# A change to a kernel

A Trainium2 kernel in raw Bass. Each change is traced through the code before it is run; then its result is given, and at the end why.

## The inputs

From the reference program:

~~~python
kernel_name = 'mk_adj_preln_d1_adj_r2_6f2ef9'
~~~

The reference program's inputs, by name, type and shape:

~~~text
x: float32 [16, 512, 384]
adj: float32 [16, 512, 512]
L0_gnn_Wl: float32 [2, 384, 384]
L0_gnn_bl: float32 [2, 384]
L0_gnn_Ws: float32 [2, 384, 384]
L0_gnn_bs: float32 [2, 384]
L0_gnn_Wr: float32 [2, 384, 384]
L0_gnn_br: float32 [2, 384]
L0_gnn_ln_w: float32 [2, 384]
L0_gnn_ln_b: float32 [2, 384]
~~~

## The kernel

This version passes the check below. Parts that the changes do not touch are left out, as marked.

~~~python
from contextlib import ExitStack
import concourse.bass as bass
from concourse import mybir
F32 = mybir.dt.float32
F32R = mybir.dt.float32r
# ... lines 6 to 12 stand in the diff
    assert pairs > 2
    TILES = n_rows // P
    KB = dim // P
    EXT = dim + 2
    LINE = 64
    HW_ROW = -(-EXT * 4 // LINE) * (LINE // 4)
    scale = 1.0 / float(dim) ** 0.5
    STEPS = 2 * layers
    assert (TILES, layers) == (4, 2)
# ... lines 22 to 30 stand in the diff
    SCORED = [slice(0, 3), slice(1, 4), slice(2, 4), slice(0, 4, 3)]
    OFF_BLOCKS = [slice(1, 3), slice(2, 4), slice(3, 4), slice(0, 1)]
# ... lines 33 to 35 left out
    EIGHT = (8, 8, 8, 8)
    FOUR = (4, 4, 4, 4)
    THREE = (3, 3, 3, 3)
    ONE = (1, 1, 1, 1)
    N_P = (12, 12, 12, 12)
    N_E = (0, 0, 4, 4)
    N_M = (0, 0, 1, 1)
    N_Z = (4, 4, 0, 0)
    N_HT = (0, 3, 3, 0)
# ... lines 45 to 47 left out
    LEAD_T = KB
    ctx = ExitStack()
    with ctx:
        def sb(name, shape, dt=F32):
            return ctx.enter_context(nc.sbuf_tensor(name, shape, dt))
        def sem(name):
            return ctx.enter_context(nc.semaphore(name))
        w_hi = sb("w_hi", [P, layers, KB, 3 * dim], F32R)
        w_lo = sb("w_lo", [P, layers, KB, 3 * dim], F32R)
        ht_hi = sb("ht_hi", [P, 2, KB, n_rows], F32R)
        ht_lo = sb("ht_lo", [P, 2, KB, n_rows], F32R)
        et_hi = sb("et_hi", [P, TILES, n_rows], F32R)
        et_lo = sb("et_lo", [P, TILES, n_rows], F32R)
        hw_hi = sb("hw_hi", [P, TILES, 2, HW_ROW], F32R)
        hw_lo = sb("hw_lo", [P, TILES, 2, dim], F32R)
        dg = sb("dg", [P, 2, 2, 2, P], F32R)
        e_sb = sb("e_sb", [P, TILES, n_rows])
        adj_sb = [sb(f"adj_{g}", [P, TILES, n_rows]) for g in "ab"]
        x_sb = [sb(f"x_{g}", [P, TILES, dim]) for g in "ab"]
        x_norm = sb("x_norm", [P, TILES, dim])
# ... lines 68 to 74 stand in the diff
        ident = sb("ident", [P, P])
        tri = sb("tri", [P, 2, P])
        diag_junk = sb("diag_junk", [P, TILES, P])
        hs = sb("hs", [P, TILES, EXT])
        minus_half = sb("minus_half", [P, TILES])
# ... lines 80 to 87 left out
        mv = sb("mv", [P, TILES, 2])
        var_eps = sb("var_eps", [P, TILES])
# ... lines 90 to 103 stand in the diff
        max_done = sem("max_done")
        exp_done = sem("exp_done")
# ... lines 106 to 110 left out
        p_ready = sem("p_ready")
        p_freed = sem("p_freed")
# ... lines 113 to 116 left out
        t_ready = sem("t_ready")
        c_ready = sem("c_ready")
        c_freed = sem("c_freed")
        hw_hi_done = sem("hw_hi_done")
        hw_lo_done = sem("hw_lo_done")
        ht_f32_done = sem("ht_f32_done")
        ht_hi_done = sem("ht_hi_done")
        ht_lo_done = sem("ht_lo_done")
        x_stats_done = sem("x_stats_done")
        x_rstd_done = sem("x_rstd_done")
        x_shift_done = sem("x_shift_done")
        x_norm_act_done = sem("x_norm_act_done")
# ... lines 129 to 137 left out
        z_done = sem("z_done")
        centred = sem("centred")
        affine_done = sem("affine_done")
# ... lines 141 to 146 stand in the diff
        vec_loaded = sem("vec_loaded")
        col_loaded = sem("col_loaded")
# ... lines 149 to 151 left out
        w_lo1_done = sem("w_lo1_done")
# ... lines 153 to 155 left out
        XS = 2 * TILES + 1
        X_ACT = 2
        def at(it, s, count, per):
            return it * sum(per) + (sum(per[:s]) + count)
        def place(it, s, unit):
            return it * len(ALL_UNITS) + sum(len(ORDERS[r]) for r in range(s)) + ORDERS[s].index(unit)
        def bank(it, s, *unit):
            return rot_ps[place(it, s, unit) % ROT]
# ... lines 164 to 167 left out
                body(it, it == 0, it == pairs - 1)
        def blocks(columns, which):
# ... lines 170 to 180 stand in the diff
            def load_w(c):
                layer, kb = chunks[c]
                sp.dma_start(w_stages[c], w_t[layer, kb * P:(kb + 1) * P, :]).then_inc(w_loaded[c], 16)
            def load_bias(layer):
# ... lines 185 to 190 stand in the diff
                load_w(c)
# ... lines 192 to 223 stand in the diff
                    if not last:
                        sp.dma_start(x_sb[g][:, :, :], rows(x, it * 2 + (2 + g))).then_inc(x_loaded[g], 16)
            all_pairs(pair)
            sp.wait_ge(out_stored, 16 * (n_graphs * TILES + 1))
        @block.tensor
        def _(pe):
            def products(dst, pairs_of_operands, first=True, last=True):
                n = len(pairs_of_operands)
                for m, (a_hi, a_lo, b_hi, b_lo) in enumerate(pairs_of_operands):
                    pe.matmul(dst, a_hi, b_hi, start=first and m == 0, stop=False)
                    pe.matmul(dst[:, 0:b_lo.shape[1]], a_hi, b_lo, start=False, stop=False)
                    done = pe.matmul(dst, a_lo, b_hi, start=False, stop=last and m == n - 1)
                return done
            pe.wait_ge(zeros_done, 1)
            for _ in range(5):
                pe.matmul(rot_ps[0][:, :], diag_junk[:, 0, :], flat(diag_junk, 0, n_rows), start=True, stop=True)
            pe.wait_ge(consts, 8)
            pe.wait_ge(x_norm_dve_done, TILES - X_ACT)
            pe.wait_ge(x_norm_act_done, X_ACT)
            for db in range(KB):
# ... lines 244 to 246 left out
                done.then_inc(t_ready, 1)
            def step(it, s, first, last):
                final = last and s == STEPS - 1
                cur, layer = s % 2, s // 2
                a_t = [ht_hi[:, cur], ht_lo[:, cur]]
                def wait_bank(*unit):
# ... lines 253 to 256 left out
                    if before[0] == "P":
                        pe.wait_ge(p_freed, at(turn, r, p_count(*before[1:]), N_P))
                    elif before[0] == "T":
                        pe.wait_ge(ht_lo_done, LEAD_T + at(turn, r, before[1] + 1, THREE))
                    else:
                        pe.wait_ge(m_copied, at(turn, r, 1, N_M))
                def scores(t):
                    pe.wait_ge(c_freed, at(it, s, t + 1, FOUR) - TILES)
                    lo, hi = t * P, (t + 1) * P
                    which = SCORED[t]
                    products(blocks(u_ps[t][:, :], which),
                             [(a_t[0][:, kb, lo:hi], a_t[1][:, kb, lo:hi],
                               blocks(a_t[0][:, kb, :], which), blocks(a_t[1][:, kb, :], which))
                              for kb in range(KB)]).then_inc(u_raw, 1)
                def project(t, n):
                    wait_bank("P", t, n)
                    lo, hi = t * P, (t + 1) * P
                    cols = slice(n * dim, (n + 1) * dim)
                    products(bank(it, s, "P", t, n)[:, 0:dim],
                             [(a_t[0][:, kb, lo:hi], a_t[1][:, kb, lo:hi],
                               w_hi[:, layer, kb, cols], w_lo[:, layer, kb, cols])
                              for kb in range(KB)]).then_inc(p_ready, 1)
                def mirror(t):
                    pe.wait_ge(off_copied, at(it, s, (4, 2, 3, 4)[t], N_OFF))
                    for column, source in MIRRORED[t]:
                        done = pe.transpose(u_ps[t][:, column * P:(column + 1) * P],
# ... lines 283 to 293 stand in the diff
                    wait_bank("M")
                    for t in range(TILES):
                        done = pe.transpose(bank(it, s, "M")[:, t * P:(t + 1) * P],
                                            neg_max[:, t:t + 1].to_broadcast([P, P]), ident[:, :])
                    done.then_inc(m_ready, 1)
                def attend(i):
                    dst = u_ps[i][:, 0:EXT]
                    lo, hi = i * P, (i + 1) * P
                    for m, j in enumerate(j for j in range(TILES) if j != i):
                        if i == 0:
                            pe.wait_ge(et_lo_done, at(it, s, j + 1, FOUR))
                            pe.wait_ge(hw_lo_done, at(it, s, 2 * j + 2, EIGHT))
                        n = int(j < i)
                        products(dst, [(et_hi[:, j, lo:hi], et_lo[:, j, lo:hi],
                                        hw_hi[:, j, n, 0:EXT], hw_lo[:, j, n, :])], first=m == 0, last=False)
                    pe.wait_ge(dg_done, at(it, s, 2 * (i + 1), N_DG))
                    products(dst, [(dg[:, i % 2, 0, n, :], dg[:, i % 2, 1, n, :],
                                    hw_hi[:, i, n, 0:EXT], hw_lo[:, i, n, :])
                                   for n in range(2)], first=False).then_inc(c_ready, 1)
                def first_scores():
                    for kb in range(KB):
                        pe.wait_ge(ht_lo_done, kb + 1)
                        for t in range(TILES):
                            lo, hi, which = t * P, (t + 1) * P, SCORED[t]
                            done = products(blocks(u_ps[t][:, :], which),
                                            [(a_t[0][:, kb, lo:hi], a_t[1][:, kb, lo:hi],
                                              blocks(a_t[0][:, kb, :], which), blocks(a_t[1][:, kb, :], which))],
                                            first=kb == 0, last=kb == KB - 1)
                            if kb == KB - 1:
                                done.then_inc(u_raw, 1)
                if first and s == 0:
                    first_scores()
                else:
                    pe.wait_ge(ht_lo_done, LEAD_T + at(it, s, 0, THREE))
                    for t in range(TILES):
                        scores(t)
                if first and s == 0:
                    pe.wait_ge(w_lo0_done, KB)
                if first and s == 2:
                    pe.wait_ge(w_lo1_done, KB)
# ... lines 334 to 337 left out
                for what in ORDERS[s][2:]:
                    if what[0] == "P":
# ... lines 340 to 370 stand in the diff
                act.activation(ht_hi[:, 0, db, :], rot_ps[(db - KB) % ROT][:, :], ACT.Relu).then_inc(ht_hi_done, 1)
            for c in range(1, KB):
                round_w(c)
            def step(it, s, first, last):
                final = last and s == STEPS - 1
                layer = s // 2
                def copy_off(t):
# ... lines 378 to 380 left out
                    act.activation(u_off[:, OFF_AT[t] * P:OFF_AT[t] * P + width],
                                   u_ps[t][:, first_block * P:first_block * P + width],
                                   ACT.Copy).then_inc(off_copied, 1)
                def exp(t):
                    if layer == 0:
                        act.wait_ge(u_full, at(it, s, MIRROR_ORDER.index(t) + 1, FOUR))
                        act.activation(u_ps[t][:, :], u_ps[t][:, :], ACT.Exp, scale=scale,
# ... lines 388 to 391 left out
                def row_sum(t):
                    act.wait_ge(max_done, at(it, s, t + 1, N_E))
                    act.activation(e_sb[:, t, :], u_ps[t][:, :], ACT.Exp, bias=neg_max[:, t:t + 1],
                                   scale=scale, accum_out=z_sum[:, s % 2, t:t + 1]).then_inc(row_sum_done, 1)
                def copy_max():
                    act.wait_ge(m_ready, at(it, s, 1, N_M))
                    act.activation(m_rows, bank(it, s, "M")[:, :], ACT.Copy).then_inc(m_copied, 1)
                def round_proj(t):
                    for n in range(2):
                        act.wait_ge(p_freed, at(it, s, p_count(t, n), N_P))
                        act.activation(hw_hi[:, t, n, 0:dim], proj[:, t % 2, n, :], ACT.Copy).then_inc(hw_hi_done, 1)
                def round_e(i):
                    act.wait_ge(masked, at(it, s, i + 1, FOUR))
                    act.activation(et_hi[:, i, :], e_sb[:, i, :], ACT.Copy).then_inc(et_hi_done, 1)
                def normalise(before):
                    act.wait_ge(shift_done, at(it, before, 1, N_SHIFT))
                    if before == 0:
                        act.wait_ge(out_stored, it * 128 + 16)
# ... lines 410 to 421 stand in the diff
                                   scale=gamma_t[:, db:db + 1]).then_inc(ht_f32_done, 1)
                    act.wait_ge(ht_f32_done, at(it, s, db + 1, N_HT))
                    act.activation(ht_hi[:, parity, db, :], ht_f32[:, db, :], ACT.Copy).then_inc(ht_hi_done, 1)
# ... lines 425 to 428 left out
                if layer == 0:
# ... lines 430 to 434 left out
                    round_e(0)
                    round_e(1)
# ... lines 437 to 444 stand in the diff
                    round_proj(0)
                    copy_max()
                    exp(0)
                    exp(1)
                    round_proj(1)
                    exp(2)
# ... lines 451 to 474 stand in the diff
                    round_w(KB + 2)
            all_pairs(lambda it, first, last: [step(it, s, first, last) for s in range(STEPS)])
        @block.vector
# ... lines 478 to 505 stand in the diff
                                         in1=ht_hi[:, 0, db, :].bitcast(F32), op0=ALU.max,
                                         op1=ALU.subtract).then_inc(ht_lo_done, 1)
            for c in range(1, KB):
                dve.wait_ge(w_hi_done, c + 1)
                dve.tensor_tensor(w_lo[:, 0, c, :], w_stages[c], w_hi[:, 0, c, :].bitcast(F32),
                                  ALU.subtract).then_inc(w_lo0_done, 1)
            dve.wait_ge(w_lo0_done, KB)
            dve.wait_ge(zeros_done, 1)
            dve.wait_ge(consts, 6)
# ... lines 515 to 522 stand in the diff
                                      accum_out=neg_max[:, t:t + 1]).then_inc(max_done, 1)
                def mask(t):
# ... lines 525 to 527 left out
                    dve.tensor_tensor(e_sb[:, t, :], u_ps[t][:, :], adj_sb[g][:, t, :],
                                      ALU.mult).then_inc(masked, 1)
                def e_low(i):
                    dve.wait_ge(et_hi_done, at(it, s, i + 1, FOUR))
                    dve.tensor_tensor(et_lo[:, i, :], e_sb[:, i, :], et_hi[:, i, :].bitcast(F32),
                                      ALU.subtract).then_inc(et_lo_done, 1)
                def shift_scores(t):
# ... lines 535 to 537 left out
                    dve.scalar_tensor_tensor(out=u_ps[t][:, :], in0=u_ps[t][:, :], scalar=scale, in1=m_rows,
                                             op0=ALU.mult, op1=ALU.add).then_inc(shifted, 1)
                def diagonal(t):
                    dve.wait_ge(masked, at(it, s, t + 1, FOUR))
                    dve.scalar_tensor_tensor(out=diag_junk[:, t, :], in0=e_sb[:, t, t * P:(t + 1) * P],
                                             scalar=1.0, in1=ident[:, :], op0=ALU.mult, op1=ALU.mult,
                                             accum_out=e_diag[:, t:t + 1]).then_inc(diag_done, 1)
                def evacuate(t, n):
                    if first and s in (0, 2) and (t, n) == (0, 0):
                        dve.wait_ge(bias_loaded[layer], 48)
                    dve.wait_ge(p_ready, at(it, s, p_count(t, n), N_P))
                    if n == 2:
                        if t == 0 and s in (1, 2):
                            dve.wait_ge(z_done, at(it, s, 0, N_Z))
                        dst = hs[:, t, 0:dim]
                    else:
                        if t >= 2:
                            dve.wait_ge(hw_lo_done, at(it, s, 2 * t + (n - 3), EIGHT))
                        dst = proj[:, t % 2, n, :]
                    dve.tensor_tensor(dst, bank(it, s, "P", t, n)[:, 0:dim], bias[:, layer, n, :],
                                      ALU.add).then_inc(p_freed, 1)
                def h_low(db):
# ... lines 560 to 571 stand in the diff
                    dve.wait_ge(den_done, at(it, s, nth, ONE))
                    dve.scalar_tensor_tensor(out=den_eps[:, cols], in0=den[:, cols], scalar=1e-12,
                                             in1=den[:, cols], op0=ALU.mult, op1=ALU.mult).then_inc(den_eps_done, 1)
                def variance(cols, nth, aggregated):
                    dve.wait_ge(den_eps_done, at(it, s, nth, ONE))
                    dve.wait_ge(aggr_done, at(it, s, aggregated, FOUR))
                    dve.tensor_tensor(var_eps[:, cols], mv[:, cols, 1], den_eps[:, cols], ALU.add).then_inc(var_done, 1)
                def centre(i):
                    if i == 0 and s == 3:
                        dve.wait_ge(out_stored, it * 128 + 16 * (1 + TILES))
                    if i == 0 and first and s == 2:
                        dve.wait_ge(vec_loaded, 32)
                    dve.scalar_tensor_tensor(out=z[:, i, :], in0=hs[:, i, 0:dim], scalar=mv[:, i, 0:1],
                                             in1=gamma[:, :], op0=ALU.subtract,
                                             op1=ALU.mult).then_inc(centred, 1)
                def affine(t):
                    dve.wait_ge(centred, at(it, s, t + 1, N_E))
                    dve.scalar_tensor_tensor(out=z[:, t, :], in0=z[:, t, :], scalar=rstd[:, t:t + 1],
                                             in1=beta[:, :], op0=ALU.mult,
                                             op1=ALU.add).then_inc(affine_done, 1)
                def add_x(t):
                    if t == 0:
                        dve.wait_ge(x_loaded[g], it * 16 + 16)
                    dve.wait_ge(affine_done, at(it, s, t + 1, N_E))
                    dve.scalar_tensor_tensor(out=z[:, t, :], in0=z[:, t, :], scalar=0.0,
                                             in1=x_sb[g][:, t, :], op0=ALU.max,
                                             op1=ALU.add).then_inc(final_done, 1)
                def finish(i):
                    if i == 0:
                        dve.wait_ge(diag_done, at(it, s, TILES, FOUR))
                        dve.wait_ge(ones_done, at(it, s, 1, ONE))
                    else:
                        dve.wait_ge(stats_done, at(it, s, i, FOUR))
                    dve.wait_ge(c_ready, at(it, s, i + 1, FOUR))
                    dve.scalar_tensor_tensor(out=hs[:, i, 0:dim + 1], in0=hs[:, i, 0:dim + 1],
                                             scalar=e_diag[:, i:i + 1], in1=u_ps[i][:, 0:dim + 1], op0=ALU.mult,
                                             op1=ALU.add).then_inc(c_freed, 1)
                    if i > 0 and not final:
                        aggregate(i - 1)
                    dve.wait_ge(c_freed, at(it, s, i + 1, FOUR))
# ... lines 612 to 617 stand in the diff
                    evacuate(0, 1)
                    mask(1)
                    mask(2)
                    evacuate(1, 0)
# ... lines 622 to 641 stand in the diff
                        row_max(t)
                    evacuate(0, 1)
                    evacuate(1, 0)
                    evacuate(1, 1)
                    shift_scores(0)
                    shift_scores(1)
                    evacuate(2, 0)
                    shift_scores(2)
                    shift_scores(3)
                    mask(0)
# ... lines 652 to 671 stand in the diff
                    evacuate(1, 2)
                    evacuate(2, 2)
                    e_low(3)
# ... lines 675 to 686 stand in the diff
                        dve.wait_ge(stats_done, at(it, s, i + 1, FOUR))
                        aggregate(i)
# ... lines 689 to 698 left out
                for i in range(TILES):
                    finish(i)
# ... lines 701 to 718 stand in the diff
                                             op0=ALU.mult, op1=ALU.mult).then_inc(shift_done, 1)
                    return
# ... lines 721 to 723 left out
                for t in range(TILES):
                    affine(t)
# ... lines 726 to 733 stand in the diff
            pool.memset(ident[:, :], 0.0).then_inc(consts, 1)
            pool.memset(tri[:, :, :], 1.0).then_inc(consts, 1)
            pool.memset(minus_half[:, :], -0.5).then_inc(consts, 1)
            pool.wait_ge(consts, 3)
            pool.affine_select(out=ident[:, :], in_=ident[:, :], compare_op=ALU.not_equal, fill=1.0,
                               base=0, pattern=[[-1, P]], channel_multiplier=1).then_inc(consts, 1)
            pool.affine_select(out=tri[:, 0, :], in_=tri[:, 0, :], compare_op=ALU.is_gt, fill=0.0,
                               base=0, pattern=[[-1, P]], channel_multiplier=1).then_inc(consts, 1)
# ... lines 742 to 753 stand in the diff
            def split_w(c):
                pool.wait_ge(w_hi_done, c + 1)
                pool.tensor_tensor(w_lo[:, 1, c - KB, :], w_stages[c], w_hi[:, 1, c - KB, :].bitcast(F32),
                                   ALU.subtract).then_inc(w_lo1_done, 1)
            def step(it, s, first, last):
                final = last and s == STEPS - 1
                def set_ones():
                    pool.memset(hs[:, :, dim:EXT], 1.0).then_inc(ones_done, 1)
                def proj_low(t):
                    for n in range(2):
                        pool.wait_ge(hw_hi_done, at(it, s, 2 * t + (n + 1), EIGHT))
                        pool.tensor_tensor(hw_lo[:, t, n, :], proj[:, t % 2, n, :],
                                           hw_hi[:, t, n, 0:dim].bitcast(F32), ALU.subtract).then_inc(hw_lo_done, 1)
                def triangles(i):
                    if i >= 2:
                        pool.wait_ge(c_ready, at(it, s, i - 1, FOUR))
                    for part, src in enumerate((et_hi, et_lo)):
# ... lines 771 to 774 left out
                        block_t = src[:, i, i * P:(i + 1) * P].bitcast(F32)
                        pool.tensor_tensor(dg[:, i % 2, part, :, :], block_t.unsqueeze(1).to_broadcast([P, 2, P]),
                                           tri[:, :, :], ALU.mult).then_inc(dg_done, 1)
                def rstd_of(cols, nth):
                    pool.wait_ge(var_done, at(it, s, nth, ONE))
                    pool.tensor_tensor(rstd[:, cols], var_eps[:, cols], minus_half[:, cols],
# ... lines 781 to 795 stand in the diff
                    proj_low(3)
                    triangles(0)
                    triangles(1)
                if first and s == 1:
                    split_w(KB + 1)
                def close_tile(i):
                    cols = slice(i, i + 1)
                    pool.wait_ge(c_freed, at(it, s, i + 1, FOUR))
                    pool.tensor_scalar(den[:, cols], z_sum[:, s % 2, cols], 1e-10, hs[:, i, dim:dim + 1],
                                       ALU.mult, ALU.add).then_inc(den_done, 1)
                    pool.wait_ge(den_done, at(it, s, i + 1, ONE))
                    pool.tensor_scalar(den_eps[:, cols], den[:, cols], 1e-12, den[:, cols],
                                       ALU.mult, ALU.mult).then_inc(den_eps_done, 1)
                    pool.wait_ge(den_eps_done, at(it, s, i + 1, ONE))
                    pool.wait_ge(aggr_done, at(it, s, i + 1, FOUR))
                    pool.tensor_tensor(var_eps[:, cols], mv[:, cols, 1], den_eps[:, cols], ALU.add).then_inc(var_done, 1)
                    rstd_of(cols, i + 1)
                if final:
# ... lines 814 to 821 left out
                if first and s == 0:
                    split_w(KB)
# ... lines 824 to 831 stand in the diff
    import concourse.bacc as bacc
# ... lines 833 to 839 stand in the diff
        "ln_w0_t": np.transpose(np.reshape(L0_gnn_ln_w[0], (-1, P))),
        "ln_b0_t": np.transpose(np.reshape(L0_gnn_ln_b[0], (-1, P))),
    }
    arrays, args = {}, {}
    for name, value in data.items():
        a = np.ascontiguousarray(value)
        arrays[f"{name}_dram"] = a
        args[name] = nc.dram_tensor(f"{name}_dram", a.shape, mybir.dt.from_np(a.dtype), kind="ExternalInput").ap()
    args["out"] = nc.dram_tensor("out_dram", x.shape, F32, kind="ExternalOutput").ap()
    build_digcn(nc, **args)
    result = run_bass_kernel_spmd(nc, [arrays], core_ids=[0])
    return result.results[0]["out_dram"]
~~~

## The check

Each version is built for the chip and then run in the instruction-level simulator with its race detector on. The run must end, and the outputs must be finite and agree with the reference within bounds. A version can fail by a data race, a semaphore race, a deadlock, NaN or inf, wrong values, a read of memory that it has not written, or a refusal by the build. The simulator fills memory that was never written with NaN and refuses most reads of bytes that still belong to an earlier tile.

## Change 1, to the kernel above

~~~diff
--- before.py
+++ after.py
@@ -6,7 +6,7 @@
 ALU = mybir.AluOpType
 ACT = mybir.ActivationFunctionType
 P = 128
-def build_digcn(nc, x, adj_t, w_t, bl, bs, br, ln_w, ln_b, ln_w0_t, ln_b0_t, out):
+def build_digcn(nc, x, x_t, adj_t, w_t, bl, bs, br, ln_w, ln_b, ln_w0_t, ln_b0_t, out):
     n_graphs, n_rows, dim = x.shape
     layers = w_t.shape[0]
     pairs = n_graphs // 2
@@ -22,9 +22,9 @@
     PROJ = [(t, n) for t in range(TILES) for n in range(2)]
     SELF = [(t, 2) for t in range(TILES)]
     TURN = [("T", db) for db in range(KB)]
-    UNITS_0 = [("P", *p) for p in PROJ + SELF] + TURN
-    UNITS_1 = [("P", *p) for p in PROJ[:4]] + [("M",)] + [("P", *p) for p in PROJ[4:] + SELF] + TURN
-    ORDERS = [UNITS_0, UNITS_0, UNITS_1, UNITS_1]
+    UNITS_0 = [("P", *p) for p in PROJ + SELF]
+    UNITS_1 = [("P", *p) for p in PROJ[:4]] + [("M",)] + [("P", *p) for p in PROJ[4:] + SELF]
+    ORDERS = [UNITS_0, UNITS_0 + TURN, UNITS_1 + TURN, UNITS_1]
     P_ORDER = PROJ + SELF
     ROT = 4
     ALL_UNITS = [(s, u) for s in range(STEPS) for u in ORDERS[s]]
@@ -68,7 +68,7 @@
         z = sb("z", [P, TILES, dim])
         proj = sb("proj", [P, 2, 2, dim])
         u_off = sb("u_off", [P, 6 * P])
-        w_stage = sb("w_stage", [P, 3 * dim])
+        xt_sb = sb("xt_sb", [P, KB, n_rows])
         bias = sb("bias", [P, layers, 3, dim])
         gamma = sb("gamma", [P, dim])
         beta = sb("beta", [P, dim])
@@ -90,14 +90,16 @@
         rstd = sb("rstd", [P, TILES])
         shift = sb("shift", [P, TILES])
         x_stats = sb("x_stats", [P, TILES, 6])
-        x_mv = sb("x_mv", [P, TILES, 2])
+        x_mv = sb("x_mv", [P, 2, 2, TILES])
         x_var_eps = sb("x_var_eps", [P, TILES])
-        x_rstd = sb("x_rstd", [P, TILES])
         x_shift = sb("x_shift", [P, TILES])
         u_ps = [ctx.enter_context(nc.psum_tensor(f"u_ps{t}", [P, n_rows], F32)) for t in range(TILES)]
         rot_ps = [ctx.enter_context(nc.psum_tensor(f"rot_ps{t}", [P, n_rows], F32)) for t in range(ROT)]
+        rows_dram = nc.dram_tensor("rows_dram", [2, 2 * n_rows], F32, kind="Internal").ap()
+        mean_b = x_norm[:, :, :].rearrange("p t n -> p (t n)")[:, 0:n_rows]
+        rstd_b = x_norm[:, :, :].rearrange("p t n -> p (t n)")[:, n_rows:2 * n_rows]
         m_rows = u_off[:, 0:n_rows]
-        ht_f32 = x_norm[:, :, :].rearrange("p t n -> p (t n)").rearrange("p (k n) -> p k n", n=n_rows)
+        ht_f32 = proj[:, :, :, :].rearrange("p a b d -> p (a b d)").rearrange("p (k n) -> p k n", n=n_rows)
         u_raw = sem("u_raw")
         u_full = sem("u_full")
         off_copied = sem("off_copied")
@@ -141,6 +143,11 @@
         final_done = sem("final_done")
         x_first = [sem(f"x_first_{t}") for t in range(TILES)]
         x_norm_loaded = sem("x_norm_loaded")
+        x_rows_stored = sem("x_rows_stored")
+        x_rows_spread = sem("x_rows_spread")
+        xt_loaded = sem("xt_loaded")
+        xt_centred = sem("xt_centred")
+        xt_scaled = sem("xt_scaled")
         x_loaded = [sem(f"x_loaded_{g}") for g in "ab"]
         adj_loaded = [sem(f"adj_loaded_{g}") for g in "ab"]
         bias_loaded = [sem(f"bias_loaded_{layer}") for layer in range(layers)]
@@ -170,11 +177,12 @@
             return columns.rearrange("p (b c) -> p b c", c=P)[:, which, :]
         def rows(dram, graph):
             return dram[graph].rearrange("(t p) n -> p t n", p=P)
+        def stat_rows(dram, graph):
+            return dram[graph].rearrange("(p t) n -> p t n", t=TILES)
         def flat(tile, lo, hi):
             return tile[:, :, :].rearrange("p t n -> p (t n)")[:, lo:hi]
         chunks = [(layer, kb) for layer in range(layers) for kb in range(KB)]
-        w_stages = [flat(e_sb, 0, 3 * dim), flat(z, 0, 3 * dim), w_stage[:, :]]
-        w_stages += [w_stage[:, :]] * KB
+        w_stages = [flat(e_sb, 0, 3 * dim), flat(z, 0, 3 * dim)] + [flat(x_sb[1], 0, 3 * dim)] * (1 + KB)
         block = ctx.enter_context(nc.Block())
         @block.sync
         def _(sp):
@@ -185,6 +193,18 @@
                 for n, vec in enumerate((bl, br, bs)):
                     sp.dma_start(bias[:, layer, n, :],
                                  vec[layer:layer + 1, :].to_broadcast([P, dim])).then_inc(bias_loaded[layer], 16)
+            def load_stat_rows(graph):
+                sp.dma_start(x_norm[:, :, :], stat_rows(x, graph)).then_inc(x_norm_loaded, 16)
+            def load_xt(graph):
+                sp.dma_start(xt_sb[:, :, :], x_t[graph].rearrange("(k p) n -> p k n", p=P)).then_inc(xt_loaded, 16)
+            def store_x_rows(graph):
+                sp.wait_ge(x_rstd_done, graph + 1)
+                sp.dma_start(rows_dram[graph % 2].rearrange("(q p t) -> p q t", q=2, t=TILES),
+                             x_mv[:, graph % 2, :, :]).then_inc(x_rows_stored, 16)
+            def spread_x_rows(graph):
+                sp.wait_ge(x_rows_stored, 16 * graph)
+                sp.dma_start(flat(x_norm, 0, 2 * n_rows),
+                             rows_dram[graph % 2:graph % 2 + 1, :].to_broadcast([P, 2 * n_rows])).then_inc(x_rows_spread, 16)
             for t in range(0, TILES, 2):
                 sp.dma_start(x_norm[:, t, :], rows(x, 0)[:, t, :]).then_inc(x_first[t], 16)
             for c in range(KB):
@@ -192,32 +212,51 @@
             load_bias(0)
             sp.dma_start(adj_sb[0][:, :, :], rows(adj_t, 0)).then_inc(adj_loaded[0], 16)
             sp.wait_ge(t_ready, KB)
-            sp.dma_start(x_norm[:, :, :], rows(x, 1)).then_inc(x_norm_loaded, 16)
+            load_stat_rows(1)
+            load_xt(1)
             sp.dma_start(gamma_t[:, :], ln_w0_t[:, :]).then_inc(col_loaded, 16)
             sp.dma_start(beta_t[:, :], ln_b0_t[:, :]).then_inc(col_loaded, 16)
             sp.dma_start(adj_sb[1][:, :, :], rows(adj_t, 1)).then_inc(adj_loaded[1], 16)
             load_bias(1)
             sp.dma_start(gamma[:, :], ln_w[1:2, :].to_broadcast([P, dim])).then_inc(vec_loaded, 16)
             sp.dma_start(beta[:, :], ln_b[1:2, :].to_broadcast([P, dim])).then_inc(vec_loaded, 16)
-            for g in range(2):
-                sp.dma_start(x_sb[g][:, :, :], rows(x, g)).then_inc(x_loaded[g], 16)
+            sp.dma_start(x_sb[0][:, :, :], rows(x, 0)).then_inc(x_loaded[0], 16)
             sp.wait_ge(w_lo0_done, KB)
             load_w(KB)
+            store_x_rows(1)
+            spread_x_rows(1)
             def pair(it, first, last):
+                next_a, next_b = it * 2 + 2, it * 2 + 3
+                if not last:
+                    sp.wait_ge(xt_scaled, KB * (next_a - 1))
+                    load_stat_rows(next_a)
+                    sp.wait_ge(ht_lo_done, LEAD_T + at(it, 0, KB, THREE))
+                    load_xt(next_a)
                 if first:
-                    for c in range(1, KB):
-                        sp.wait_ge(w_lo1_done, c)
-                        load_w(KB + c)
+                    sp.wait_ge(w_lo1_done, 1)
+                    load_w(KB + 1)
+                if not last:
+                    sp.wait_ge(x_stats_done, next_a * XS + TILES)
+                    load_stat_rows(next_b)
+                    store_x_rows(next_a)
+                    store_x_rows(next_b)
+                    spread_x_rows(next_a)
+                if first:
+                    sp.wait_ge(w_lo1_done, 2)
+                    load_w(KB + 2)
+                    sp.wait_ge(w_lo1_done, KB)
+                    sp.dma_start(x_sb[1][:, :, :], rows(x, 1)).then_inc(x_loaded[1], 16)
                 for g in range(2):
                     s = 2 + g
                     if not last:
                         sp.wait_ge(masked, at(it, s, TILES, FOUR))
                         sp.dma_start(adj_sb[g][:, :, :], rows(adj_t, it * 2 + (2 + g))).then_inc(adj_loaded[g], 16)
                         if g == 0:
+                            sp.wait_ge(xt_scaled, KB * next_a)
+                            spread_x_rows(next_b)
+                        else:
                             sp.wait_ge(ht_lo_done, LEAD_T + at(it, s, KB, THREE))
-                        else:
-                            sp.wait_ge(t_ready, LEAD_T + at(it, s, KB, THREE))
-                        sp.dma_start(x_norm[:, :, :], rows(x, it * 2 + (2 + g))).then_inc(x_norm_loaded, 16)
+                            load_xt(next_b)
                     for t in range(TILES):
                         sp.wait_ge(final_done, it * (2 * TILES) + (TILES * g + t + 1))
                         sp.dma_start(rows(out, it * 2 + g)[:, t, :], z[:, t, :]).then_inc(out_stored, 16)
@@ -283,11 +322,10 @@
                                             u_off[:, source * P:(source + 1) * P], ident[:, :])
                     done.then_inc(u_full, 1)
                 def turn_h(db):
-                    src = z if s in (1, 2) else x_norm
                     wait_bank("T", db)
                     for t in range(TILES):
                         done = pe.transpose(bank(it, s, "T", db)[:, t * P:(t + 1) * P],
-                                            src[:, t, db * P:(db + 1) * P], ident[:, :])
+                                            z[:, t, db * P:(db + 1) * P], ident[:, :])
                     done.then_inc(t_ready, 1)
                 def spread_max():
                     pe.wait_ge(max_done, at(it, s, TILES, N_E))
@@ -340,31 +378,27 @@
                         project(*what[1:])
                     elif what[0] == "M":
                         spread_max()
-                    elif not final:
+                    else:
                         if what[1] == 0:
-                            if s in (1, 2):
-                                pe.wait_ge(z_done, at(it, s, 0, N_Z))
-                            else:
-                                nth = it * 2 + (2 if s == 0 else 3)
-                                pe.wait_ge(x_norm_act_done, X_ACT + TILES * (nth - 1))
+                            pe.wait_ge(z_done, at(it, s, 0, N_Z))
                         turn_h(what[1])
                 for i in range(TILES):
                     attend(i)
             all_pairs(lambda it, first, last: [step(it, s, first, last) for s in range(STEPS)])
         @block.scalar
         def _(act):
-            def x_normalise(count, tiles):
-                act.wait_ge(x_shift_done, count)
-                for t in tiles:
+            def x_normalise_first():
+                act.wait_ge(x_shift_done, 1)
+                for t in range(X_ACT):
                     act.activation(x_norm[:, t, :], x_norm[:, t, :], ACT.Identity, bias=x_shift[:, t:t + 1],
-                                   scale=x_rstd[:, t:t + 1]).then_inc(x_norm_act_done, 1)
+                                   scale=x_mv[:, 0, 1, t:t + 1]).then_inc(x_norm_act_done, 1)
             def round_w(c):
                 layer, kb = chunks[c]
                 act.wait_ge(w_loaded[c], 16)
                 act.activation(w_hi[:, layer, kb, :], w_stages[c], ACT.Copy).then_inc(w_hi_done, 1)
             for t in range(1, TILES, 2):
                 act.dma_start(x_norm[:, t, :], rows(x, 0)[:, t, :]).then_inc(x_first[t], 16)
-            x_normalise(1, range(X_ACT))
+            x_normalise_first()
             round_w(0)
             for db in range(KB):
                 act.wait_ge(t_ready, db + 1)
@@ -410,12 +444,15 @@
                     for t in range(TILES):
                         act.activation(z[:, t, :], hs[:, t, 0:dim], ACT.Identity, bias=shift[:, t:t + 1],
                                        scale=rstd[:, t:t + 1]).then_inc(z_done, 1)
+                def round_x(db):
+                    graph = it * 2 + (1 if s == 0 else 2)
+                    act.wait_ge(xt_scaled, KB * (graph - 1) + (db + 1))
+                    act.activation(ht_hi[:, 1 - s % 2, db, :], xt_sb[:, db, :], ACT.Copy).then_inc(ht_hi_done, 1)
                 def round_h(db):
-                    act.wait_ge(t_ready, LEAD_T + at(it, s, db + 1, THREE))
+                    act.wait_ge(t_ready, LEAD_T + at(it, s, db + 1, N_HT))
                     src, parity = bank(it, s, "T", db)[:, :], 1 - s % 2
-                    if s in (0, 3):
-                        act.activation(ht_hi[:, parity, db, :], src, ACT.Relu).then_inc(ht_hi_done, 1)
-                        return
+                    if db == 0:
+                        act.wait_ge(hw_lo_done, at(it, s, 2 * TILES, EIGHT))
                     if first and s == 1 and db == 0:
                         act.wait_ge(col_loaded, 32)
                     act.activation(ht_f32[:, db, :], src, ACT.Relu, bias=beta_t[:, db:db + 1],
@@ -437,8 +474,6 @@
                     round_proj(1)
                     round_e(2)
                     round_e(3)
-                    if s == 0 and not first:
-                        x_normalise(it * 2 + 2, range(0, 2))
                 else:
                     for t in range(TILES):
                         row_sum(t)
@@ -451,24 +486,16 @@
                     round_e(0)
                     exp(3)
                     round_e(1)
-                    if s == STEPS - 1 and not last:
-                        x_normalise(it * 2 + 3, range(0, 2))
                 if first and s == 1:
                     round_w(KB + 1)
                 round_proj(2)
                 if layer == 1:
                     round_e(2)
                     round_e(3)
-                if s == 0 and not first:
-                    x_normalise(it * 2 + 2, range(2, TILES))
-                elif s == STEPS - 1 and not last:
-                    x_normalise(it * 2 + 3, range(2, TILES))
                 round_proj(3)
-                if first and s == 0:
-                    x_normalise(2, range(TILES))
                 if not final:
                     for db in range(KB):
-                        round_h(db)
+                        round_h(db) if s in (1, 2) else round_x(db)
                 if first and s == 0:
                     round_w(KB)
                 if first and s == 1:
@@ -478,28 +505,29 @@
         def _(dve):
             def x_statistics(t):
                 dve.bn_stats(x_stats[:, t, :], x_norm[:, t, :]).then_inc(x_stats_done, 1)
-            def x_variance(count):
+            def x_variance(graph):
+                dve.wait_ge(x_stats_done, graph * XS + TILES)
                 for t in range(TILES):
-                    dve.bn_aggr(x_mv[:, t, :], x_stats[:, t, :]).then_inc(x_stats_done, 1)
-                dve.wait_ge(x_stats_done, (count - 1) * XS + 2 * TILES)
-                dve.tensor_scalar(x_var_eps[:, :], x_mv[:, :, 1], 1e-5, None, ALU.add).then_inc(x_stats_done, 1)
-            def x_shift_of(count):
-                dve.wait_ge(x_rstd_done, count)
-                dve.scalar_tensor_tensor(out=x_shift[:, :], in0=x_mv[:, :, 0], scalar=-1.0, in1=x_rstd[:, :],
+                    dve.bn_aggr(x_mv[:, graph % 2, :, t], x_stats[:, t, :]).then_inc(x_stats_done, 1)
+                dve.wait_ge(x_stats_done, graph * XS + 2 * TILES)
+                if graph > 0:
+                    dve.wait_ge(x_rstd_done, graph)
+                dve.tensor_scalar(x_var_eps[:, :], x_mv[:, graph % 2, 1, :], 1e-5, None,
+                                  ALU.add).then_inc(x_stats_done, 1)
+            def x_normalise_first():
+                dve.wait_ge(x_rstd_done, 1)
+                dve.scalar_tensor_tensor(out=x_shift[:, :], in0=x_mv[:, 0, 0, :], scalar=-1.0, in1=x_mv[:, 0, 1, :],
                                          op0=ALU.mult, op1=ALU.mult).then_inc(x_shift_done, 1)
-            def x_normalise_rest():
+                dve.wait_ge(x_shift_done, 1)
                 for t in range(X_ACT, TILES):
-                    dve.tensor_scalar(x_norm[:, t, :], x_norm[:, t, :], x_rstd[:, t:t + 1], x_shift[:, t:t + 1],
+                    dve.tensor_scalar(x_norm[:, t, :], x_norm[:, t, :], x_mv[:, 0, 1, t:t + 1], x_shift[:, t:t + 1],
                                       ALU.mult, ALU.add).then_inc(x_norm_dve_done, 1)
             dve.memset(diag_junk[:, :, :], 0.0).then_inc(zeros_done, 1)
             for t in range(TILES):
                 dve.wait_ge(x_first[t], 16)
                 x_statistics(t)
-            dve.wait_ge(x_stats_done, TILES)
-            x_variance(1)
-            x_shift_of(1)
-            dve.wait_ge(x_shift_done, 1)
-            x_normalise_rest()
+            x_variance(0)
+            x_normalise_first()
             for db in range(KB):
                 dve.wait_ge(ht_hi_done, db + 1)
                 dve.scalar_tensor_tensor(out=ht_lo[:, 0, db, :], in0=rot_ps[(db - KB) % ROT][:, :], scalar=0.0,
@@ -515,8 +543,16 @@
             def step(it, s, first, last):
                 final = last and s == STEPS - 1
                 g, layer = s % 2, s // 2
-                early = first and s == 0
-                ahead = None if last else {2: it * 2 + 3, 3: it * 2 + 4}.get(s)
+                next_a, next_b = it * 2 + 2, it * 2 + 3
+                def x_stats_of(graph, tiles):
+                    if tiles[0] == 0:
+                        dve.wait_ge(x_norm_loaded, 16 * graph)
+                    for t in tiles:
+                        x_statistics(t)
+                def x_scale(graph, db):
+                    dve.wait_ge(xt_centred, KB * (graph - 1) + (db + 1))
+                    dve.scalar_tensor_tensor(out=xt_sb[:, db, :], in0=xt_sb[:, db, :], scalar=0.0, in1=rstd_b,
+                                             op0=ALU.max, op1=ALU.mult).then_inc(xt_scaled, 1)
                 def row_max(t):
                     dve.wait_ge(u_full, at(it, s, MIRROR_ORDER.index(t) + 1, FOUR))
                     dve.tensor_scalar(e_sb[:, t, :], u_ps[t][:, :], -scale, None, ALU.mult, ALU.min,
@@ -560,12 +596,9 @@
                     dve.wait_ge(ht_hi_done, LEAD_T + at(it, s, db + 1, THREE))
                     parity = 1 - s % 2
                     hi = ht_hi[:, parity, db, :].bitcast(F32)
-                    if s in (0, 3):
-                        dve.scalar_tensor_tensor(out=ht_lo[:, parity, db, :], in0=bank(it, s, "T", db)[:, :], scalar=0.0,
-                                                 in1=hi, op0=ALU.max, op1=ALU.subtract).then_inc(ht_lo_done, 1)
-                    else:
-                        dve.tensor_tensor(ht_lo[:, parity, db, :], ht_f32[:, db, :], hi,
-                                          ALU.subtract).then_inc(ht_lo_done, 1)
+                    src = ht_f32 if s in (1, 2) else xt_sb
+                    dve.tensor_tensor(ht_lo[:, parity, db, :], src[:, db, :], hi,
+                                      ALU.subtract).then_inc(ht_lo_done, 1)
                 def denominator(cols, nth):
                     dve.scalar_tensor_tensor(out=den[:, cols], in0=z_sum[:, s % 2, cols], scalar=1e-10,
                                              in1=hs[:, cols, dim], op0=ALU.mult, op1=ALU.add).then_inc(den_done, 1)
@@ -612,6 +645,12 @@
                     dve.bn_stats(stats[:, i, :], hs[:, i, 0:dim]).then_inc(stats_done, 1)
                 def aggregate(i):
                     dve.bn_aggr(mv[:, i, :], stats[:, i, :]).then_inc(aggr_done, 1)
+                if first and s == 0:
+                    x_stats_of(1, range(TILES))
+                    x_variance(1)
+                if s == 1 and not last:
+                    x_stats_of(next_a, range(TILES))
+                    x_variance(next_a)
                 if layer == 0:
                     evacuate(0, 0)
                     mask(0)
@@ -622,20 +661,25 @@
                     mask(3)
                     e_low(0)
                     evacuate(1, 1)
+                    if s == 1 and not last:
+                        x_stats_of(next_b, range(0, 2))
                     e_low(1)
                     e_low(2)
                     evacuate(2, 0)
-                    if early:
-                        dve.wait_ge(x_norm_loaded, 16)
-                        x_statistics(0)
+                    if s == 1 and not last:
+                        x_stats_of(next_b, range(2, TILES))
                     e_low(3)
+                    if s == 1 and not last:
+                        x_variance(next_b)
                     diagonal(0)
                     evacuate(2, 1)
-                    if early:
-                        x_statistics(1)
                     diagonal(1)
                     diagonal(2)
                     diagonal(3)
+                    evacuate(3, 0)
+                    evacuate(3, 1)
+                    for t in range(TILES):
+                        evacuate(t, 2)
                 else:
                     evacuate(0, 0)
                     for t in range(TILES):
@@ -652,20 +696,10 @@
                     evacuate(2, 1)
                     mask(1)
                     mask(2)
-                if early:
-                    x_statistics(2)
-                    x_statistics(3)
-                    dve.wait_ge(x_stats_done, XS + TILES)
-                evacuate(3, 0)
-                if early:
-                    x_variance(2)
-                if layer == 1:
+                    evacuate(3, 0)
                     mask(3)
                     e_low(0)
-                evacuate(3, 1)
-                if early:
-                    x_shift_of(2)
-                if layer == 1:
+                    evacuate(3, 1)
                     e_low(1)
                     evacuate(0, 2)
                     e_low(2)
@@ -675,12 +709,12 @@
                     evacuate(3, 2)
                     for t in range(TILES):
                         diagonal(t)
-                else:
-                    for t in range(TILES):
-                        evacuate(t, 2)
-                if not final:
+                if s in (1, 2):
                     for db in range(KB):
                         h_low(db)
+                if s == 0:
+                    for db in range(KB):
+                        x_scale(next_a - 1, db)
                 if final:
                     for i in range(TILES):
                         finish(i)
@@ -701,18 +735,16 @@
                     if layer == 1 and 0 < i < TILES - 1:
                         dve.wait_ge(aggr_done, at(it, s, i, FOUR))
                         centre(i - 1)
-                    if ahead is not None and i in (1, 2):
-                        if i == 1:
-                            dve.wait_ge(x_norm_loaded, (ahead - 1) * 16)
-                        x_statistics(2 * i - 2)
-                        x_statistics(2 * i - 1)
+                    if s in (0, 3) and i < 2:
+                        for db in ((0,), (1, 2))[i]:
+                            h_low(db)
+                    if s == 2 and not last and i in (1, 2):
+                        for db in ((0, 1), (2,))[i - 1]:
+                            x_scale(next_a, db)
                 dve.wait_ge(stats_done, at(it, s, TILES, FOUR))
                 denominator(slice(0, TILES), 1)
                 aggregate(TILES - 1)
                 variance(slice(0, TILES), 1, TILES)
-                if ahead is not None:
-                    dve.wait_ge(x_stats_done, (ahead - 1) * XS + TILES)
-                    x_variance(ahead)
                 if layer == 0:
                     dve.wait_ge(rstd_done, at(it, s, 1, ONE))
                     dve.scalar_tensor_tensor(out=shift[:, :], in0=mv[:, :, 0], scalar=-1.0, in1=rstd[:, :],
@@ -726,8 +758,6 @@
                     if t > 0:
                         add_x(t - 1)
                 add_x(TILES - 1)
-                if ahead is not None:
-                    x_shift_of(ahead)
             all_pairs(lambda it, first, last: [step(it, s, first, last) for s in range(STEPS)])
         @block.gpsimd
         def _(pool):
@@ -742,12 +772,18 @@
             pool.affine_select(out=tri[:, 1, :], in_=tri[:, 1, :], compare_op=ALU.is_gt, fill=0.0,
                                base=0, pattern=[[1, P]], channel_multiplier=-1).then_inc(consts, 1)
             pool.memset(rstd[:, :], 0.0).then_inc(out_stored, 16)
-            def x_rstd_of(count):
-                pool.wait_ge(x_stats_done, count * XS)
-                pool.tensor_tensor(x_rstd[:, :], x_var_eps[:, :], minus_half[:, :], ALU.pow).then_inc(x_rstd_done, 1)
+            def x_rstd_of(graph):
+                pool.wait_ge(x_stats_done, (graph + 1) * XS)
+                pool.tensor_tensor(x_mv[:, graph % 2, 1, :], x_var_eps[:, :], minus_half[:, :],
+                                   ALU.pow).then_inc(x_rstd_done, 1)
+            def x_centre(graph):
+                pool.wait_ge(xt_loaded, 16 * graph)
+                pool.wait_ge(x_rows_spread, 16 * graph)
+                for db in range(KB):
+                    pool.tensor_tensor(xt_sb[:, db, :], xt_sb[:, db, :], mean_b, ALU.subtract).then_inc(xt_centred, 1)
             pool.memset(hw_hi[:, :, :, dim:dim + 1].bitcast(F32), 1.0).then_inc(consts, 1)
             pool.memset(hw_hi[:, :, :, dim + 1:EXT].bitcast(F32), 0.0).then_inc(consts, 1)
-            x_rstd_of(1)
+            x_rstd_of(0)
             pool.wait_ge(w_hi_done, 1)
             pool.tensor_tensor(w_lo[:, 0, 0, :], w_stages[0], w_hi[:, 0, 0, :].bitcast(F32),
                                ALU.subtract).then_inc(w_lo0_done, 1)
@@ -781,15 +817,23 @@
                                        ALU.pow).then_inc(rstd_done, 1)
                 if not (first and s == 0):
                     pool.wait_ge(den_done, at(it, s, 0, ONE))
+                if first and s == 0:
+                    x_rstd_of(1)
+                if s == 1 and not last:
+                    x_rstd_of(it * 2 + 2)
                 proj_low(0)
                 set_ones()
                 proj_low(1)
+                if s == 0:
+                    x_centre(it * 2 + 1)
+                if s == 2 and not last:
+                    x_centre(it * 2 + 2)
                 if s < 2:
                     triangles(0)
                     proj_low(2)
-                    if first and s == 0:
-                        x_rstd_of(2)
                     triangles(1)
+                    if s == 1 and not last:
+                        x_rstd_of(it * 2 + 3)
                     proj_low(3)
                 else:
                     proj_low(2)
@@ -824,8 +868,6 @@
                 if first and s == 1:
                     split_w(KB + 2)
                 rstd_of(slice(0, TILES), 1)
-                if s >= 2 and not last:
-                    x_rstd_of(it * 2 + (s + 1))
             all_pairs(lambda it, first, last: [step(it, s, first, last) for s in range(STEPS)])
 def kernel(x, adj, L0_gnn_Wl, L0_gnn_bl, L0_gnn_Ws, L0_gnn_bs, L0_gnn_Wr, L0_gnn_br, L0_gnn_ln_w, L0_gnn_ln_b):
     import numpy as np
@@ -833,7 +875,7 @@
     from concourse.bass_utils import run_bass_kernel_spmd
     nc = bacc.Bacc("TRN2", target_bir_lowering=False, num_devices=1)
     data = {
-        "x": x, "adj_t": np.transpose(adj, (0, 2, 1)),
+        "x": x, "x_t": np.transpose(x, (0, 2, 1)), "adj_t": np.transpose(adj, (0, 2, 1)),
         "w_t": np.transpose(np.concatenate((L0_gnn_Wl, L0_gnn_Wr, L0_gnn_Ws), axis=1), (0, 2, 1)),
         "bl": L0_gnn_bl, "bs": L0_gnn_bs, "br": L0_gnn_br,
         "ln_w": L0_gnn_ln_w, "ln_b": L0_gnn_ln_b,
~~~

### Trace

1. Hunks in order.
- Signature: new `x_t`.
- Orders: `TURN` stays only in steps 1 and 2.
- Buffers: `w_stage` goes and `xt_sb` comes; `x_mv` becomes `[P,2,2,TILES]` and `x_rstd` goes; new DRAM `rows_dram`; `mean_b`/`rstd_b` are views of `x_norm`; `ht_f32` becomes a view of `proj`.
- Semaphores: five new ones.
- `w_stages[2..5]` now lie in `x_sb[1]`.
- SP: `load_stat_rows`, `load_xt`, `store_x_rows`, `spread_x_rows`, and a new order in `pair`.
- PE: transposes from `z` only.
- ACT: `x_normalise` goes; `round_x` comes; `round_h` counts by `N_HT` and waits on `hw_lo_done`.
- DVE: new `x_variance`, `x_stats_of`, `x_scale`; `h_low` moves for s=0 and s=3.
- Pool: `x_rstd_of(graph)` and `x_centre`.
- Host: `x_t` is added.

2. Shapes. `KB` is 3 (three `N_HT` turns), so dim=384 and n_rows=512. `xt_sb` is 3·512 floats. `proj` holds 2·2·384=1536 floats = 3·512, so the `ht_f32` view fits. `x_norm` holds 1536 floats, and `mean_b`/`rstd_b` use 0..1023.

3. Space in bytes per partition:
- w 55296, ht 24576, et 16384, hw_hi 12800, hw_lo 12288, dg 4096: 125440.
- e_sb 8192, adj 16384, x_sb 12288, x_norm, z, proj and xt_sb 24576, u_off 3072: 189952.
- bias 9216, gamma and beta 3072, ident 512, tri 1024, diag_junk 2048, hs 6176: 212000.
- Small tensors are about 500, some of them declared in left-out lines.
The Trainium skill's SBUF page gives about 208 KiB usable, 212992. The sum lies just below it. Allocator padding is unseen, so a small risk remains.

4. Values. `stat_rows` puts row 4p+t at partition p, slot t. The store writes q·512+p·4+t, which is the row number, mean first and rstd second. `max(x-mean,0)*rstd` equals the ReLU of the normalised x because rstd>0. The math holds.

5. Banks. Units per step are 12, 15, 16, 13, in total 56, a multiple of 4. Does the lead's use of banks 1..3 meet step 0's first units unguarded? `first_scores` waits for `ht_lo_done` 1, 2, 3 on PE first, and those increments follow DVE's last reads. T banks in s=1 are read by `round_h`; their reuse waits for `ht_lo_done`, which comes later still. `t_ready` now rises 3 only in s=1 and 2, and `N_HT`=(0,3,3,0) matches.

6. `ht_f32` over `proj`. `round_h(0)` waits `hw_lo_done` at 8 for the step, so Pool's reads and ACT's rounding of `proj` are complete. The next writer is `evacuate(0,0)` on DVE, after `h_low` has waited `ht_hi_done` for all three blocks, which covers ACT's reads. That alias is ordered.

7. Weight staging in `x_sb[1]`. Chunk 3 loads after `w_lo0_done` 3, chunk 4 after `w_lo1_done` 1, chunk 5 after 2, and x after `w_lo1_done` 3. Each split follows its rounding. First use of x there is `add_x` in s=3, behind `x_loaded[1]`.

8. Statistics counts. XS=9. Graph 0: stats 4, aggregates 8, eps 9. Graph 1: waits 13, 17, and Pool 18. `x_var_eps` is rewritten only after `x_rstd_done` ≥ graph. Slot 1 of `x_mv` is rewritten for graph 3 after load 2, which followed `xt_scaled` 3, which followed spread 1, which waited for store 1. That is closed.

9. Progress, first pair.
- s=0: DVE takes graph 1's statistics at `x_norm_loaded` 16; Pool makes `x_rstd_done` 2; SP stores and spreads 1; Pool centres; DVE scales to 3.
- SP then loads rows 2 (sem 32). After `ht_lo_done` 6 it loads xt 2, and after `w_lo1_done` 1 chunk 4.
- s=1: DVE's graph 2 statistics wait 32, which is issued. SP sees `x_stats_done` 22 and loads rows 3 (48). DVE reads them between e_low calls; Pool's `x_rstd_of(3)` sits before `proj_low(3)`, while of the step's `hw_lo_done` counts DVE needs only 1 to reach `x_variance(3)`. Chunk 5 waits behind spread 2, and its consumers come at the end of s=1. No cycle appears.

10. `x_norm` overwrites. Rows 3 over rows 2: `x_stats_done` 22 covers all four reads. Spread 2 over rows 3: `store_x_rows(3)` waited `x_rstd_done` 4, past all bn_stats. Spread 3 over spread 2: `xt_scaled` 6 covers both readers. Rows 4 wait for 9. All are ordered.

11. Do the new DMA semaphores ever have two transfers in flight at a partial wait? `x_norm_loaded`: load 3 is issued only after DVE consumed load 2. `xt_loaded` and `x_rows_spread`: each next issue follows the consumption of the former. These close.

12. `x_rows_stored` is different. In pair 0, SP runs `store_x_rows(next_a)`, `store_x_rows(next_b)`, `spread_x_rows(next_a)` with next_a=2, next_b=3. Before these the value is 16, from store 1. Store 2 adds 16 and store 3 adds 16, so 48 in the end. `spread_x_rows(2)` waits `x_rows_stored, 16 * graph` = 32. Both stores are already issued and only one is required by the value.

13. Is store 2 complete before store 3 is issued? Between them stands only `sp.wait_ge(x_rstd_done, 4)`, a Pool signal that says nothing about store 2's DMA. Sharing the SP queue does not help: the Trainium skill's page on DMA says completion is not FIFO per issuing engine, and that two DMAs in flight on one semaphore can fill each other's counts. So 32 can be met by store 3's increments while `rows_dram[0]` is not yet landed, and spread 2 reads that row.

14. Does printed code show the same partial wait elsewhere? `bias_loaded` 48, `col_loaded` 32 and `vec_loaded` 32 wait for full totals. `out_stored` at 16·(1+TILES) is waited while the second graph's stores are not yet issued, since they need later `final_done`. `x_first[t]` and `w_loaded[c]` are one per transfer. Step 12's wait is the only one of its kind. `spread_x_rows(3)` waits 48, with nothing beyond it in flight.

15. Remaining places. `round_x` for s=3 waits for `xt_scaled` of graph 2, produced in s=2. `h_low` in s=0 and 3 follows in the finish loop, and `load_xt` waits on its last increment. The final step's early exit lies in left-out lines.

16. Weighing. Step 13's fault occurs in pair 0 on every schedule, as a wait that different increments can meet; the unordered read of `rows_dram` is its consequence. Values may well be correct in a timed run. The space margin is a lesser risk. The forecast is a semaphore race at the wait on `x_rows_stored`.

Verdict before the run: it fails with a semaphore race (chance of passing: 17 in 100).

### Result

The version failed with a data race.

~~~text
RaceCondition: Single-core race (core 0)
READ(hs) without proper synchronization with prior op WRITE(hs) which is DVE instruction #48, but this READ is only synchronized with DVE instructions through #47.
Prior Instruction I-10406 : DVE TensorTensor wait:S[p_ready]>=9 out=[dt.float32@hs_set:[[1544, 128], [1, 384]]] in=[dt.float32@rot_ps0_set:[[512, 128], [1, 384]], dt.float32@bias_set+768:[[2304, 128], [1, 384]]] op=AluOpType.add  update:S[p_freed]++1
Current Instruction I-10422 : DVE TensorScalarPtr wait:S[c_ready]>=1 out=[dt.float32@hs_set:[[1544, 128], [1, 385]]] in=[dt.float32@hs_set:[[1544, 128], [1, 385]], dt.float32@e_diag_set:[[4, 128], [1, 1]], dt.float32@u_ps0_set:[[512, 128], [1, 385]]] op0=AluOpType.mult reverse0=False op1=AluOpType.add reverse1=False apply_transpose=False is_tensor_scalar_addr=False is_scalar_tensor_tensor=True is_tensor_tensor_scan=False negate_second_output=False  update:S[c_freed]++1
~~~

## Trying a fix

DVE #48 is `evacuate(0, 2)` of step 0 (`p_ready` >= 9): it writes `hs`, and its `p_freed` increment is the ninth. `finish(0)` reads `hs` after waits on `diag_done`, `ones_done` and `c_ready` 1. Step 0 issues its diagonals before the SELF evacuations, and PE's last bank wait reaches only `p_freed` 8, which is #47. The old step 0 carried the later counts through the TURN banks, to `c_ready` and to the `h_low` before `finish`; taking `TURN` out of step 0 and moving `h_low` behind `finish`, with `x_scale` in its place, lost that. Steps 1 and 2 keep `h_low`, and layer 1 runs its diagonals last. A wait for all twelve `p_freed` in `finish(0)` covers every tile. Steps 12 and 13 name another slip: store 3 must also wait until store 2 is counted.

~~~diff
--- before.py
+++ after.py
@@ -200,4 +200,5 @@
             def store_x_rows(graph):
                 sp.wait_ge(x_rstd_done, graph + 1)
+                sp.wait_ge(x_rows_stored, 16 * (graph - 1))
                 sp.dma_start(rows_dram[graph % 2].rearrange("(q p t) -> p q t", q=2, t=TILES),
                              x_mv[:, graph % 2, :, :]).then_inc(x_rows_stored, 16)
@@ -632,4 +633,5 @@
                 def finish(i):
                     if i == 0:
+                        dve.wait_ge(p_freed, at(it, s, 3 * TILES, N_P))
                         dve.wait_ge(diag_done, at(it, s, TILES, FOUR))
                         dve.wait_ge(ones_done, at(it, s, 1, ONE))
~~~

All twelve evacuations precede `finish(0)` in DVE order, so the count `at(it, s, 12, N_P)` is reachable and covers the `hs` writes of all four tiles. Store 3 is then issued only after `x_rows_stored` is 32, so its increments come after those that spread 2 counts; store 1 waits for 0. Neither wait closes a cycle or adds space. The remaining risk is another ordering that the old `h_low` or PE turns supplied through left-out lines. Chance of passing: 77 in 100.

The patched version passed the check.

The pass confirms that both waits fit without a deadlock and that the `hs` read is ordered; no run tested either wait alone, and the patched version was not run on a chip. The old `h_low` carried counts 9 to 11, not the twelfth; `stats_done` orders tiles 1 to 3, so 9 suffices. PE's bank wait rests partly on left-out lines. Store 3 gives up its overlap with store 2.

## Why change 1 failed

The deciding rule is on the Trainium skill's VectorE page: program order on the Vector engine does not make a same-engine read-after-write safe. Before the change, place 12, `("T", 0)`, reused the bank of place 8, `("P", 0, 2)`, so the evacuation's count likely reached `finish(0)` through PE, `t_ready`, ACT's `ht_hi_done` and `h_low`.

On a chip this pair is likely harmless. Three evacuations and three `x_scale` operations lie between, and the Trainium skill's VectorE page measured that one intervening DVE op removed the stale read. That is a measurement, not a guarantee, and was not run here.

The trace in hindsight. No step listed the waits that left with the moved `h_low`. Step 5 recounted the banks after `TURN` left step 0 but looked only at bank reuse. Step 15 passed the place with "`h_low` in s=0 and 3 follows in the finish loop" and did not ask what ordered `finish(0)`. The same move in the kernel's step 3 is safe, since its diagonals follow the evacuations and `diag_done` covers them.

Steps 12 and 13 hold by the code: store 3's increments were ordered neither after the wait for 32 nor after the increments which that wait is meant to count. No run shows this race, and the patched version no longer has it. Step 16 ranked it first, although `finish(0)` of step 0 comes earlier.

To carry over. When a change removes or moves a block that waited on other engines, list every earlier access, on any engine and on the waiting engine itself, that those waits also covered, and check each later access to the same bytes again. Here, as far as the printed lines show, a bank-reuse wait on PE was the only order between two Vector instructions.
